# A change to a kernel

A Trainium2 kernel in raw Bass. Each change is traced through the code before it is run; then its result is given, and at the end why.

## The inputs

The reference program's inputs, by name, type and shape:

~~~text
x: float32 [4, 256, 256]
ctx_512: float32 [4, 256, 64]
L0_xattn_W0: float32 [8, 64, 32]
L0_xattn_a_self0: float32 [8, 32]
L0_xattn_a_neigh0: float32 [8, 32]
L0_xattn_b0: float32 [8, 32]
L0_xattn_W1: float32 [8, 256, 32]
L0_xattn_a_self1: float32 [8, 32]
L0_xattn_a_neigh1: float32 [8, 32]
L0_xattn_b1: float32 [8, 32]
L0_ffn_gate_w: float32 [16, 256]
L0_ffn_w_gate: float32 [16, 256, 176]
L0_ffn_w_up: float32 [16, 256, 176]
L0_ffn_w_down: float32 [16, 176, 256]
L0_ffn_sw_gate: float32 [256, 352]
L0_ffn_sw_up: float32 [256, 352]
L0_ffn_sw_down: float32 [352, 256]
L1_xattn_Wq: float32 [2048, 256]
L1_xattn_w_kc_q: float32 [16, 128, 192]
L1_xattn_w_kc_kv: float32 [16, 128, 64]
L1_xattn_W_qr: float32 [16, 192, 64]
L1_xattn_W_kr: float32 [16, 64, 64]
L1_xattn_Wo: float32 [256, 2048]
L1_ffn_w13: float32 [1408, 256]
L1_ffn_w2: float32 [256, 704]
L1_ffn_norm_w: float32 [704]
~~~

## The kernel

This version passes the check below. Parts that the changes do not touch are left out, as marked.

~~~python
from contextlib import ExitStack
import numpy as np
import concourse.bass as bass
from concourse import mybir
F32 = mybir.dt.float32
F16 = mybir.dt.float16
BF16 = mybir.dt.bfloat16
U32 = mybir.dt.uint32
ALU = mybir.AluOpType
ACT = mybir.ActivationFunctionType
AX_X = mybir.AxisListType.X
P = 128
# ... lines 13 to 15 left out
TB = S // P
KT = D // P
CD = 64
GH, GO = 8, 32
# ... lines 20 to 29 left out
def build(nc, a, out):
    ctx = ExitStack()
    with ctx:
        def sb(name, shape, dt=F32):
            return ctx.enter_context(nc.sbuf_tensor(name, shape, dt))
        def sem(name):
            return ctx.enter_context(nc.semaphore(name))
# ... lines 37 to 88 left out
        Sm = sb("Sm", [P, 2, TB, GH])
        Ri = sb("Ri", [P, TB, GH])
        rX = at([TB, GH, GO])
# ... lines 92 to 160 left out
        before = place[0]
# ... lines 162 to 197 left out
        q2 = piece([2, HID], BF16)
        yt = piece([2, D])
        weighed = piece([HID])
        is1 = sb("is1", [P, 2])
        is2 = sb("is2", [P, 2])
        fstat = sb("fstat", [P, B, 6])
        fveps = sb("fveps", [P, B, TB])
        fnow = sb("fnow", [P, 6])
        amax1 = sb("amax1", [P, 1])
        amax2 = sb("amax2", [P, 1])
        scl1 = sb("scl1", [P, 1])
        scl2 = sb("scl2", [P, 1])
        ms = sb("ms", [P, 1])
        msq = sb("msq", [P, 1])
        rms = sb("rms", [P, 1])
        unround = sb("unround", [P, 1])
        eout = nc.dram_tensor("eout", (ZROW + 1, D), F32, kind="Internal").ap()
        ld_x = sem("ld_x")
        ld_ctxT = sem("ld_ctxT")
        ld_gat = sem("ld_gat")
        ld_const = sem("ld_const")
        ld_attn = sem("ld_attn")
        ld_ffn0 = sem("ld_ffn0")
        ld_sh = sem("ld_sh")
        ld_w13 = sem("ld_w13")
        ld_kv = sem("ld_kv")
        st_out = [sem(f"st_out{g}") for g in range(2)]
        st_eout = [sem(f"st_eout{g}") for g in range(2)]
        st_z = sem("st_z")
        consts_ready = sem("consts_ready")
        abd_ready = sem("abd_ready")
        wa_mm = sem("wa_mm")
        wa_ready = sem("wa_ready")
        ctxb_ready = sem("ctxb_ready")
        nbrow_mm = sem("nbrow_mm")
        nb_split = sem("nb_split")
# ... lines 234 to 239 stand in the diff
        agg_read = sem("agg_read")
        elu_ready = sem("elu_ready")
        elu_exp = sem("elu_exp")
        h_ready = sem("h_ready")
        veps_ready = sem("veps_ready")
        rstd_ready = sem("rstd_ready")
        u_ready = sem("u_ready")
        leak_done = sem("leak_done")
        e_ready = sem("e_ready")
        exp_done = sem("exp_done")
        et_mm = sem("et_mm")
        et_evac = sem("et_evac")
        agg_mm = sem("agg_mm")
        rows_mm = sem("rows_mm")
        x1_ready = sem("x1_ready")
        xln_ready = sem("xln_ready")
        lnT_mm = sem("lnT_mm")
        lnT_evac = sem("lnT_evac")
        split_ready = sem("split_ready")
        cT_mm = sem("cT_mm")
        cT_evac = sem("cT_evac")
        dT_mm = sem("dT_mm")
        dT_evac = sem("dT_evac")
        nT_mm = sem("nT_mm")
        nT_evac = sem("nT_evac")
        c_mm = sem("c_mm")
        c_evac = sem("c_evac")
        d_mm = sem("d_mm")
        d_evac = sem("d_evac")
        n_mm = sem("n_mm")
        n_evac = sem("n_evac")
        p_mm = sem("p_mm")
        p_evac = sem("p_evac")
        logit_mm = sem("logit_mm")
        route_exp_in = sem("route_exp_in")
        route_exp = sem("route_exp")
# ... lines 276 to 345 left out
        def _(sp):
            sp.sem_inc(st_out[0], 16)
            sp.sem_inc(st_out[1], 16)
            sp.sem_inc(st_eout[0], 16)
            sp.sem_inc(st_eout[1], 16)
# ... lines 351 to 390 left out
            sp.dma_start(nwb[:, :], a["nw"].partition_broadcast(P)).then_inc(ld_w13, 16)
            sp.dma_start(w13f, a["w13T"].rearrange("(k p) n -> p k n", p=P)).then_inc(ld_w13, 16)
            sp.dma_start(w2f[:, 0:5, :], a["w2T"][0:5 * P, :].rearrange("(k p) n -> p k n", p=P),
                         ).then_inc(ld_w13, 16)
            sp.dma_start(w2f[0:HID - 5 * P, 5, :], a["w2T"][5 * P:HID, :]).then_inc(ld_w13, 16)
            sp.wait_ge(disp_mm, 8)
            sp.dma_start(swg[:, :, :], a["swg"].rearrange("(k p) n -> p k n", p=P)).then_inc(ld_sh, 16)
            sp.dma_start(swu[:, :, :], a["swu"].rearrange("(k p) n -> p k n", p=P)).then_inc(ld_sh, 16)
            with sp.Fori(0, E // NW - 1) as i:
                for f in range(NW):
                    sp.wait_ge(exo_ready, i * NW + (f + 1) + 1)
                    sp.dma_start(eout[bass.ds(i * (NW * CAP) + f * CAP, CAP), :], eoS[:, f % 2, :],
                                 ).then_inc(st_eout[f % 2], 16)
                    load_expert(i * NW + (NW + f), f)
            for f in range(NW):
                sp.wait_ge(exo_ready, E - NW + f + 1 + 1)
                sp.dma_start(eout[(E - NW + f) * CAP:(E - NW + f + 1) * CAP, :], eoS[:, f % 2, :],
                             ).then_inc(st_eout[f % 2], 16)
            with sp.Fori(0, B) as b:
                for t in range(TB):
                    sp.wait_ge(f_out, b * TB + (t + 1) + 1)
                    sp.dma_start(out[bass.ds(b * S + t * P, P), :], yt[:, t, :]).then_inc(st_out[t], 16)
            sp.wait_ge(st_out[0], 16 * B + 16)
            sp.wait_ge(st_out[1], 16 * B + 16)
            sp.wait_ge(st_eout[0], 16 * (E // 2) + 16)
            sp.wait_ge(st_eout[1], 16 * (E // 2) + 16)
            sp.wait_ge(st_z, 16)
        @block.tensor
        def _(pe):
            pe.sem_inc(agg_mm, 1)
            pe.sem_inc(et_mm, 1)
            pe.sem_inc(q_mm, 1)
            pe.sem_inc(et2_mm, 1)
            pe.sem_inc(cx_mm, 1)
            pe.sem_inc(exd_mm, 1)
            pe.sem_inc(o_mm, 1)
# ... lines 427 to 432 stand in the diff
                mm = pe.matmul(bank[0][0:CD, 0:16], w0T[:, k, :], abd[:, 0, k, :], start=k == 0, stop=k == 1)
            mm.then_inc(wa_mm, 1)
            for f in range(KT):
                for k in range(KT):
                    mm = pe.matmul(bank[1 + f][:, 0:16], w1T[:, k, f * P:(f + 1) * P], abd[:, 1, k, :],
                                   start=k == 0, stop=k == 1)
            mm.then_inc(wa_mm, 1)
            pe.wait_ge(wa_ready, 13)
            pe.wait_ge(ld_const, 16 * 4)
            def prep(p, k, j):
                l, bb = k // 2, k % 2
                nk = l + 1
                ft = [ctxb[:, bb, :]] if l == 0 else [hT[bb][:, 0, :], hT[bb][:, 1, :]]
                if j == 2:
# ... lines 447 to 456 stand in the diff
                        for i in range(nk):
                            rhs, c = ((was[l][:, i, :], GH), ((w1 if l else w0)[:, i, :], D))[j]
                            mm = pe.matmul(bk[:, t * c:(t + 1) * c], ft[i][:, t * P:(t + 1) * P], rhs,
                                           start=i == 0, stop=i == nk - 1)
                else:
                    for h in (2 * j - 4, 2 * j - 3):
                        mm = pe.matmul(bk[:, (h % 2) * S:(h % 2 + 1) * S], pick[:, h, :], parts[:, :],
                                       start=True, stop=True)
                mm.then_inc(prep_mm, 1)
            def neighbour_rows(p, k):
                l, bb = k // 2, k % 2
                if l == 0:
                    pe.wait_ge(ctxb_ready, p * 2 + (bb + 1))
# ... lines 470 to 476 stand in the diff
                mm.then_inc(nbrow_mm, 1)
            def head_transposes(p, i):
                n = p * 32 + i
                pe.wait_ge(exp_done, p * 64 + (2 * i + 2) + 1)
                pe.wait_ge(et_evac, p * 32 + max(i - 1, 0) + 1)
                for t in range(TB):
                    for m in range(TB):
                        c = m * S + t * P
                        mm = pe.transpose(bank[4 + i % 2][:, c:c + P], Ex[:, i % 2, t, m * P:(m + 1) * P], ident[:, :])
                mm.then_inc(et_mm, 1)
# ... lines 487 to 493 stand in the diff
                for m in range(TB):
                    mm = pe.matmul(bank[6 + k % 2][32 * j:32 * j + 32, (h // 4) * S:(h // 4 + 1) * S],
                                   featS[:, k % 2, m, h * GO:(h + 1) * GO], ETs[:, i % 2, m, :],
# ... lines 497 to 506 stand in the diff
                        mm = pe.transpose(bank[2][:, c:c + P],
                                          rX[:, t, 4 * g:4 * g + 4, :].rearrange("p h o -> p (h o)"), ident[:, :])
                mm.then_inc(sums_mm, 1)
            def to_rows(p, bb):
                pe.wait_ge(h_ready, p * 4 + (bb + 3))
                pe.wait_ge(lnT_evac, p * 2 + bb + 1)
                for t in range(TB):
                    for g in range(KT):
                        c = t * D + g * P
                        mm = pe.transpose(bank[3][:, c:c + P], hT[bb][:, g, t * P:(t + 1) * P], ident[:, :])
                mm.then_inc(rows_mm, 1)
            def ln_transposes(p, bb):
                pe.wait_ge(xln_ready, p * 4 + (2 * bb + 2))
                for k in range(KT):
                    for t in range(TB):
                        c = k * S + t * P
                        mm = pe.transpose(bank[3][:, c:c + P], xln[:, t, k * P:(k + 1) * P], ident[:, :])
                mm.then_inc(lnT_mm, 1)
            with pe.Fori(0, B // 2) as p:
                neighbour_rows(p, 0)
                for j in range(6):
                    prep(p, 0, j)
                for i in range(4 * GH + 1):
                    k, h = i // GH, i % GH
                    if i < 4 * GH:
# ... lines 532 to 538 stand in the diff
                            neighbour_rows(p, k + 1)
                            prep(p, k + 1, 0)
                        if h == 4:
                            prep(p, k + 1, 1)
                        if h == 5:
                            prep(p, k + 1, 2)
                        if h == 6:
                            prep(p, k + 1, 3)
                            prep(p, k + 1, 4)
                        if h == 7:
                            prep(p, k + 1, 5)
                    if k == 3 and h == 4:
                        to_rows(p, 0)
                    if i == 4 * GH:
                        ln_transposes(p, 0)
                to_rows(p, 1)
                ln_transposes(p, 1)
            pe.wait_ge(lnT_evac, B + 1)
            pe.wait_ge(ld_ffn0, 16 * 3)
            for t in range(NT):
                for k in range(KT):
                    mm = pe.matmul(bank[7][:, t * E:(t + 1) * E], xlnT[:, k, t * P:(t + 1) * P], gwT[:, k, :],
                                   start=k == 0, stop=k == 1)
            mm.then_inc(logit_mm, 1)
            pe.wait_ge(ld_attn, 16 * 6)
            for j in range(AJ):
                for h in (2 * j, 2 * j + 1):
                    mm = pe.matmul(bank[j // 2][h % 2 * CD:(h % 2 + 1) * CD, j % 2 * AQ:(j % 2 + 1) * AQ],
                                   krT[:, h, :], qrT[:, h, :], start=True, stop=True, tile_position=(0, h % 2 * CD))
                if j % 2 == 1:
                    mm.then_inc(cT_mm, 1)
            pe.wait_ge(sel_ready, 1)
            mm = pe.matmul(bank[6][:, 0:P], upper[:, :], selb[:, :, :].rearrange("p t e -> p (t e)"),
                           start=True, stop=True)
            for k in range(1, NT):
                mm = pe.matmul(bank[6][:, k * E:P], onesb[:, :], selb[:, 0:NT - k, :].rearrange("p t e -> p (t e)"),
                               start=False, stop=True, skip_group_check=True)
# ... lines 576 to 846 left out
        def _(act):
            act.sem_inc(prep_act, 1)
            act.sem_inc(sums_evac, 1)
            act.sem_inc(elu_exp, 1)
            act.sem_inc(et_evac, 1)
            act.sem_inc(lnT_evac, 1)
            act.sem_inc(exo_ready, 1)
            act.sem_inc(q_evac, 1)
            act.sem_inc(ex2_ready, 1)
            act.sem_inc(et2_act, 1)
            act.sem_inc(exp_done, 1)
            act.sem_inc(f_q2, 1)
            act.sem_inc(f_q2T, 1)
            def prep_copy(p, k, j):
                act.wait_ge(prep_mm, p * 24 + (6 * k + j + 1) + 1)
                if j == 1:
                    act.wait_ge(agg_mm, p * 32 + max(8 * (k - 1), 0) + 1)
                    dst = featS[:, k % 2, :, :].rearrange("p t d -> p (t d)")
                else:
                    act.wait_ge(leak_done, p * 64 + max(16 * (k - 1), 0) + 1)
                    dst = NB[:, k % 2, 2 * j - 4:2 * j - 2, :].rearrange("p h s -> p (h s)")
                act.activation(dst, bank[j % 4][:, :], ACT.Copy).then_inc(prep_act, 1)
            with act.Fori(0, B // 2) as p:
                act.wait_ge(ld_ctxT, 16)
                act.wait_ge(prep_mm, p * 24 + 1)
                for bb in range(2):
                    act.activation(ctxb[:, bb, :], ctxT[:, bass.ds(p * (2 * S) + bb * S, S)],
                                   ACT.Copy).then_inc(ctxb_ready, 1)
                for j in (1, 3):
                    prep_copy(p, 0, j)
                for i in range(4 * GH + 1):
                    k, h = i // GH, i % GH
                    if i < 4 * GH:
                        act.wait_ge(et_mm, p * 32 + max(i - 1, 0) + 1)
                        for t in range(TB):
                            act.wait_ge(e_ready, p * 64 + (2 * i + t + 1))
                            act.activation(Ex[:, i % 2, t, :], L[:, i % 2, t, :], ACT.Exp,
                                           bias=M[:, i % 2, t:t + 1], scale=-1.0,
                                           accum_out=Sm[:, k % 2, t, h:h + 1]).then_inc(exp_done, 1)
                    if i > 0:
                        act.wait_ge(et_mm, p * 32 + i + 1)
# ... lines 888 to 895 stand in the diff
                    if (h == 2 and i > 2) or i == 4 * GH:
# ... lines 897 to 904 stand in the diff
                        act.wait_ge(lnT_mm, p * 2 + 1)
                        act.activation(xlnT[:, :, bass.ds(p * (2 * S), S)],
                                       bank[3][:, :].rearrange("p (k s) -> p k s", k=KT),
                                       ACT.Copy).then_inc(lnT_evac, 1)
                act.wait_ge(lnT_mm, p * 2 + 2)
                act.activation(xlnT[:, :, bass.ds(p * (2 * S) + S, S)],
                               bank[3][:, :].rearrange("p (k s) -> p k s", k=KT), ACT.Copy).then_inc(lnT_evac, 1)
            act.wait_ge(route_exp_in, 1)
            act.activation(prob[:, :, :], prob[:, :, :], ACT.Exp).then_inc(route_exp, 1)
            for q in range(4):
                act.wait_ge(cT_mm, q + 1)
                act.activation(cT[:, 2 * q:2 * q + 2, :].rearrange("p j q -> p (j q)"), bank[q][:, 0:2 * AQ],
                               ACT.Copy).then_inc(cT_evac, 1)
            for q in range(4):
                act.wait_ge(c_mm, q + 1)
                act.activation(cQ[:, 2 * q:2 * q + 2, :, :].rearrange("p j t c -> p (j t c)"),
                               bank[(4, 5, 0, 1)[q]][0:96, :], ACT.Copy).then_inc(c_evac, 1)
            for q in range(2):
                act.wait_ge(dT_mm, q + 1)
                act.activation(dT[:, 4 * q:4 * q + 4, :].rearrange("p j k -> p (j k)"), bank[2 + q][:, :],
                               ACT.Copy).then_inc(dT_evac, 1)
            for q in range(2):
                act.wait_ge(d_mm, q + 1)
                act.activation(dK[:, 4 * q:4 * q + 4, :].rearrange("p j c -> p (j c)"), bank[4 + q][:, :],
                               ACT.Copy).then_inc(d_evac, 1)
            for q in range(4):
                act.wait_ge(nT_mm, q + 1)
                act.activation(nT[:, 2 * q:2 * q + 2, :].rearrange("p j d -> p (j d)"), bank[q][:, :],
                               ACT.Copy).then_inc(nT_evac, 1)
            for q in range(4):
                act.wait_ge(p_mm, q + 1)
                act.activation(Pw[:, 2 * q:2 * q + 2, :].rearrange("p j d -> p (j d)"), bank[4 + q % 2][:, :],
                               ACT.Copy).then_inc(p_evac, 1)
            for q in range(4):
                act.wait_ge(n_mm, q + 1)
                src = bank[q][:, :].rearrange("p (j t c) -> p t j c", j=2, t=2)
# ... lines 941 to 1080 left out
        def _(dve):
            dve.sem_inc(prep_dve, 1)
            dve.sem_inc(agg_read, 1)
            dve.sem_inc(x1_ready, 1)
            dve.sem_inc(x3_ready, 1)
            dve.sem_inc(et2_dve, 1)
            dve.sem_inc(exm_ready, 1)
            dve.sem_inc(cx_evac, 1)
            dve.sem_inc(f_g_ready, 1)
            dve.sem_inc(f_out, 1)
            dve.sem_inc(leak_done, 1)
            dve.sem_inc(ri2_ready, 1)
            steps = [0]
            def link(ins, base=0, alone=False):
                steps[0] += 1
                ins.then_inc(dve_step, 1)
                count = base + steps[0]
                if alone:
                    count = dve.to_reg(count)
                    dve.wait_ge(consts_ready, 1)
                dve.wait_ge(dve_step, count)
# ... lines 1102 to 1113 left out
                for t in range(TB):
                    ins = dve.tensor_scalar(dst[:, t, :], row(b, t), mv[:, t, 0:1], rstd[:, t:t + 1],
                                            ALU.subtract, ALU.mult)
                    if signal is None:
                        link(ins, base)
                    else:
                        ins.then_inc(signal, 1)
            def layernorm(b, base, veps_sem, rstd_sem, count, dst):
                layernorm_stats(b, base, veps_sem)
                layernorm_apply(b, base, rstd_sem, count, dst)
            dve.memset(unround[:, :], -ROUND).then_inc(big_ready, 1)
            dve.memset(half[:, :], -0.5).then_inc(consts_ready, 1)
            dve.memset(zrow[:, :], 0.0).then_inc(zero_ready, 1)
            for w in wan:
                dve.memset(w[:, :, :], 0.0).then_inc(zero_ready, 1)
            dve.memset(onesb[:, :], 1.0).then_inc(big_ready, 1)
            dve.memset(Lp[:, :, E:E + TOPK], BIG).then_inc(big_ready, 1)
            dve.wait_ge(ld_gat, 16 * 7)
            for l in range(2):
                for i in range(2):
                    dve.tensor_tensor(abd[:, l, :, i * GH:(i + 1) * GH], blockmask[:, :, :],
                                      acol[:, l, i, :].unsqueeze(2).to_broadcast([P, KT, GH]),
                                      ALU.mult).then_inc(abd_ready, 1)
            dve.wait_ge(ld_const, 16 * 4)
            dve.tensor_copy(identh[:, :], ident[:, :]).then_inc(big_ready, 1)
            dve.tensor_copy(upper[:, :], upperf[:, :]).then_inc(big_ready, 1)
            dve.tensor_copy(iotah[:, :], iotaf[:, :]).then_inc(big_ready, 1)
            dve.tensor_copy(pick[:, :, :], pickf[:, :].unsqueeze(2).to_broadcast([NR, GH, P])).then_inc(wa_ready, 1)
            dve.wait_ge(zero_ready, 3)
            dve.wait_ge(wa_mm, 1)
            dve.tensor_copy(was[0][:, 0, :], bank[0][0:CD, 0:GH]).then_inc(wa_ready, 1)
            for r in ROWS:
                dve.tensor_copy(wan[0][:, 0, r:r + GH], bank[0][0:CD, GH:2 * GH]).then_inc(wa_ready, 1)
            dve.wait_ge(wa_mm, 2)
            for f in range(KT):
                dve.tensor_copy(was[1][:, f, :], bank[1 + f][:, 0:GH]).then_inc(wa_ready, 1)
# ... lines 1150 to 1156 stand in the diff
                    selfp = bank[0][:, 0:TB * GH].rearrange("p (t h) -> p t h", t=TB)
                    link(dve.tensor_copy(selfS[:, k % 2, :, :], selfp), p * GAT_STEPS)
                    dve.tensor_scalar(self02[:, k % 2, :, :], selfp, 0.2, None, ALU.mult).then_inc(prep_dve, 1)
                else:
                    dve.tensor_copy(NB[:, k % 2, 2 * j - 4:2 * j - 2, :].rearrange("p h s -> p (h s)"),
                                    bank[j % 4][:, :]).then_inc(prep_dve, 1)
            def split_rows(p, k):
                dve.wait_ge(nbrow_mm, p * 4 + (k + 1))
                dve.wait_ge(prep_mm, p * 24 + 6 * k + 1)
                link(dve.tensor_copy(parts[:, :], bank[2][0:NR, 0:S]), p * GAT_STEPS)
                link(dve.tensor_tensor(rest[64:NR, :], bank[2][64:NR, 0:S], parts[64:NR, :], ALU.subtract),
                     p * GAT_STEPS)
                link(dve.tensor_copy(parts[64:NR, :], rest[64:NR, :]), p * GAT_STEPS)
                link(dve.tensor_tensor(rest[96:NR, :], rest[96:NR, :], parts[96:NR, :], ALU.subtract), p * GAT_STEPS)
                dve.tensor_copy(parts[96:NR, :], rest[96:NR, :]).then_inc(nb_split, 1)
            def elu_first(p, k):
                base = p * GAT_STEPS
                l = k // 2
                dve.wait_ge(sums_evac, p * 4 + (k + 1) + 1)
                dve.wait_ge(agg_mm, p * 32 + (8 * k + 8) + 1)
                dve.wait_ge(elu_exp, p * 4 + k + 1)
                dve.tensor_tensor(y0[:, :, :].rearrange("p g s -> p (g s)"), bank[6 + k % 2][:, :],
                                  rT[:, :, :].rearrange("p g s -> p (g s)"), ALU.mult).then_inc(agg_read, 1)
                dve.wait_ge(agg_read, p * 4 + (k + 1) + 1)
                for g in range(KT):
                    link(dve.tensor_scalar(r0[:, g, :], y0[:, g, :], bcol[:, l, g:g + 1], 0.0, ALU.add, ALU.max), base)
                link(dve.tensor_scalar(y0[:, 0, :], y0[:, 0, :], bcol[:, l, 0:1], 0.0, ALU.add, ALU.min), base)
                dve.tensor_scalar(y0[:, 1, :], y0[:, 1, :], bcol[:, l, 1:2], 0.0, ALU.add,
                                  ALU.min).then_inc(elu_ready, 1)
            def elu_last(p, k):
                dve.wait_ge(elu_exp, p * 4 + (k + 1) + 1)
                dve.scalar_tensor_tensor(hT[k % 2][:, :, :], y0[:, :, :], -1.0, r0[:, :, :], ALU.add,
                                         ALU.add).then_inc(h_ready, 1)
            def add_rows(p, bb):
                dve.wait_ge(rows_mm, p * 2 + (bb + 1))
                xb = X[:, bass.ds(p * (2 * TB) + bb * TB, TB), :].rearrange("p t d -> p (t d)")
                dve.tensor_tensor(xb, xb, bank[3][:, :], ALU.add).then_inc(x1_ready, 1)
                held = dve.to_reg(p * 2 + (bb + 1) + 1)
                dve.wait_ge(consts_ready, 1)
                dve.wait_ge(x1_ready, held)
            def keep_rows(p, bb):
                t0 = p * (2 * TB) + bb * TB
                xh = xhi[:, bass.ds(t0, TB), :]
                dve.wait_ge(xln_ready, p * 4 + (2 * bb + 2))
                link(dve.tensor_copy(xh, xln[:, :, :]), p * GAT_STEPS)
                link(dve.tensor_tensor(xlo[:, bass.ds(t0, TB), :], xln[:, :, :], xh, ALU.subtract), p * GAT_STEPS)
            def adjacency(p, bb):
                layernorm_apply(p * 2 + bb, p * GAT_STEPS, rstd_ready, p * 4 + (bb + 1), maskN[:, bb, :, :])
                link(dve.tensor_scalar(maskN[:, bb, :, :], maskN[:, bb, :, :], 1.0, -MASK, ALU.subtract,
                                       ALU.mult), p * GAT_STEPS)
            with dve.Fori(0, B // 2) as p:
                base = p * GAT_STEPS
                steps[0] = 0
                layernorm_stats(p * 2, base, veps_ready)
                split_rows(p, 0)
                prep_copy(p, 0, 0)
                prep_copy(p, 0, 2)
                adjacency(p, 0)
# ... lines 1215 to 1224 stand in the diff
                            dve.scalar_tensor_tensor(L[:, i % 2, t, :], NB[:, k % 2, h, :],
                                                     selfS[:, k % 2, t, h:h + 1], U[:, i % 4, t, :],
                                                     ALU.add, ALU.min).then_inc(leak_done, 1)
                        for t in range(TB):
                            held = dve.to_reg(p * 64 + (2 * i + t + 1) + 1)
                            dve.wait_ge(consts_ready, 1)
                            dve.wait_ge(leak_done, held)
                            dve.tensor_tensor_reduce(L[:, i % 2, t, :], L[:, i % 2, t, :], maskN[:, k % 2, t, :],
                                                     1.0, 3.4e38, ALU.add, ALU.min, M[:, i % 2, t:t + 1],
# ... lines 1234 to 1250 stand in the diff
                        prep_copy(p, k + 1, 2 * h - 10)
                    if i == 2:
                        layernorm_stats(p * 2 + 1, base, veps_ready)
                    if i == 4:
                        adjacency(p, 1)
                    if k == 3 and h == 6:
                        add_rows(p, 0)
                        layernorm_stats(p * 2, base, veps_ready)
                    if k == 3 and h == 7:
                        layernorm_apply(p * 2, base, rstd_ready, p * 4 + 3, xln, xln_ready)
                        keep_rows(p, 0)
                add_rows(p, 1)
                layernorm_stats(p * 2 + 1, base, veps_ready)
                dve.wait_ge(lnT_mm, p * 2 + 1)
                layernorm_apply(p * 2 + 1, base, rstd_ready, p * 4 + 4, xln, xln_ready)
                keep_rows(p, 1)
                assert steps[0] == GAT_STEPS, steps[0]
            dve.wait_ge(lnT_mm, B)
            base = (B // 2) * GAT_STEPS
            steps[0] = 0
            dve.wait_ge(big_ready, 6)
            dve.wait_ge(logit_mm, 1)
            link(dve.tensor_copy(Lp[:, :, 0:E], bank[7][:, 0:NT * E].rearrange("p (t e) -> p t e", t=NT)), base)
            for t in range(NT):
                link(dve.max(top8[:, t, :], Lp[:, t, :]), base)
            dve.tensor_tensor(prob[:, :, :], Lp[:, :, 0:E], top8[:, :, 4:5].to_broadcast([P, NT, E]),
                              ALU.subtract).then_inc(route_exp_in, 1)
            for t in range(NT):
                link(dve.match_replace(rep[:, t, :], top8[:, t, :], Lp[:, t, :], -BIG), base)
            link(dve.tensor_scalar(sel[:, :, :], rep[:, :, 0:E], -BIG, None, ALU.is_equal), base)
            dve.tensor_copy(selb[:, :, :], sel[:, :, :]).then_inc(sel_ready, 1)
            dve.wait_ge(route_exp, 1)
            link(dve.tensor_reduce(ssum[:, :], prob[:, :, :], AX_X, ALU.add), base)
            link(dve.reciprocal(srec[:, :], ssum[:, :]), base)
            link(dve.tensor_tensor(prob[:, :, :], prob[:, :, :], srec[:, :].unsqueeze(2).to_broadcast([P, NT, E]),
                                   ALU.mult), base)
# ... lines 1287 to 1289 left out
            link(dve.reciprocal(srec[:, :], ssum[:, :]), base)
            link(dve.tensor_tensor(wgt[:, :, :], wgt[:, :, :], srec[:, :].unsqueeze(2).to_broadcast([P, NT, E]),
# ... lines 1292 to 1297 left out
            for g in range(4):
                for t in range(NT):
                    dve.tensor_tensor(disp[:, t, 4 * g:4 * g + 4, :],
                                      iotah[:, :].unsqueeze(1).to_broadcast([P, 4, CAP]),
                                      slotv[:, t, 4 * g:4 * g + 4].unsqueeze(2).to_broadcast([P, 4, CAP]),
                                      ALU.is_equal).then_inc(disp_ready, 1)
            link(dve.tensor_tensor(key[:, :, :], rowof[:, :].unsqueeze(1).to_broadcast([P, NT, E]), rank,
# ... lines 1305 to 1310 left out
            link(dve.tensor_tensor(eq[:, :, :, :], key[:, :, :].unsqueeze(2).to_broadcast([P, NT, TOPK, E]),
                                   keytop[:, :, 0:TOPK].unsqueeze(3).to_broadcast([P, NT, TOPK, E]),
                                   ALU.is_equal), base)
            link(dve.tensor_tensor(eq[:, :, :, :], eq[:, :, :, :],
                                   wgt[:, :, :].unsqueeze(2).to_broadcast([P, NT, TOPK, E]), ALU.mult), base)
# ... lines 1316 to 1389 left out
            def att_inverse(b, j, first=False):
# ... lines 1391 to 1393 left out
                dve.reciprocal(R2[:, j % 2, :, :], S2[:, j % 2, :, :]).then_inc(ri2_ready, 1)
# ... lines 1395 to 1401 left out
            def ff_first(b, t, base):
# ... lines 1403 to 1409 left out
                link(dve.reciprocal(scl1[:, :], is1[:, t:t + 1]), base)
# ... lines 1411 to 1429 left out
            def ff_second(n, g, base):
# ... lines 1431 to 1433 left out
                link(dve.reciprocal(scl2[:, :], is2[:, g:g + 1]), base)
# ... lines 1435 to 1493 left out
            ff_largest(0, base)
            ff_second(0, 0, base)
            att_add(B - 1)
            ff_gate(1, 1, base)
            ff_first(1, 1, base)
            ff_first_integers(3, 1, base)
            ff_mean(1)
            ff_largest(1, base)
            ff_second(1, 1, base)
            dve.wait_ge(x3_ready, B + 1)
            layernorm_stats(B - 1, base, f_veps, keep_at=B - 1)
            base += steps[0]
            FF_STEPS = 27
            with dve.Fori(1, B - 1) as b:
                base3 = b * FF_STEPS + (base - FF_STEPS)
                steps[0] = 0
                for t in range(TB):
                    n = b * TB + t
                    ff_gate(n, t, base3)
                    ff_result(b * TB + (t - 2), b - 1, t)
                    ff_first(b + 1, t, base3)
                    ff_first_integers(b * TB + (t + 2), t, base3)
                    ff_mean(n)
                    ff_largest(n, base3)
                    ff_second(n, t, base3)
                assert steps[0] == FF_STEPS, steps[0]
            base += (B - 2) * FF_STEPS
            steps[0] = 0
            for n in range(NT - 2, NT):
                ff_gate(n, n % 2, base)
                ff_result(n - 2, n // 2 - 1, n % 2)
                ff_mean(n)
                ff_largest(n, base)
                ff_second(n, n % 2, base)
            for n in range(NT - 2, NT):
                ff_result(n, n // 2, n % 2)
# ... lines 1530 to 1535 stand in the diff
                k4 = kv[:, b * TB:(b + 1) * TB, :]
                d4 = kvr[:, b * TB:(b + 1) * TB, 0, :]
                t4 = kvt[:, b * TB:(b + 1) * TB, :]
                H2 = CD // 2
                pool.tensor_tensor(d4, k4, cosd[:, :, :], ALU.mult).then_inc(pool_step, 1)
                pool.tensor_tensor(t4[:, :, 0:H2], k4[:, :, H2:CD], sind[:, :, 0:H2], ALU.mult,
                                   ).then_inc(pool_step, 1)
                pool.tensor_tensor(t4[:, :, H2:CD], k4[:, :, 0:H2], sind[:, :, H2:CD], ALU.mult,
                                   ).then_inc(pool_step, 1)
                pool.wait_ge(pool_step, 5 * b + 3)
                pool.tensor_tensor(d4[:, :, 0:H2], d4[:, :, 0:H2], t4[:, :, 0:H2], ALU.subtract,
                                   ).then_inc(pool_step, 1)
                pool.tensor_tensor(d4[:, :, H2:CD], d4[:, :, H2:CD], t4[:, :, H2:CD], ALU.add,
                                   ).then_inc(pool_step, 1)
            pool.wait_ge(pool_step, 5 * B)
            pool.tensor_copy(kvr[:, :, 1, :], kvr[:, :, 0, :]).then_inc(kvr_ready, 1)
            pool.wait_ge(consts_ready, 1)
            def root(count, veps_sem, rstd_sem, src=None, dst=None):
                pool.wait_ge(veps_sem, count)
# ... lines 1555 to 1579 stand in the diff
            pool.wait_ge(disp_mm, 8)
            for part in range(3):
                y = w13p[:, part, :, :]
                pool.wait_ge(pool_step, 5 * B + part)
                pool.tensor_copy(y, w13f).then_inc(w13_part, 1)
                pool.wait_ge(w13_part, part + 1)
                if part < 2:
                    pool.tensor_tensor(w13f, w13f, y, ALU.subtract).then_inc(pool_step, 1)
            pool.wait_ge(idx_ready, 1)
            pool.wait_ge(st_eout[0], 16 * (E // 2) + 16)
            pool.wait_ge(st_eout[1], 16 * (E // 2) + 16)
            pool.wait_ge(st_z, 16)
            for t in range(NT):
                if t == 6:
                    root(1, l2_veps, l2_rstd)
                for k in range(TOPK):
                    pool.indirect_dma_start(out=gath[:, t * TOPK + k, :], out_offset=None, in_=eout[:, :],
                                            in_offset=bass.IndirectOffsetOnAxis(ap=idx[:, t, k:k + 1], axis=0),
                                            ).then_inc(g_ld[t], 16)
            def normalise(b, j):
                held = pool.to_reg(b * 8 + (j + 1) + 1)
                pool.wait_ge(consts_ready, 1)
                pool.wait_ge(ri2_ready, held)
                for t in range(TB):
                    for h in range(2):
                        pool.tensor_scalar(E2[:, j % 2, t, h, :], E2[:, j % 2, t, h, :],
                                           R2[:, j % 2, t, h:h + 1], 1.0, ALU.mult,
                                           ALU.mult).then_inc(en2_ready, 1)
            normalise(0, 0)
            normalise(0, 1)
            with pool.Fori(0, B - 1) as b:
                root(b + 2, l2_veps, l2_rstd)
                for j in range(2, AH // 2):
                    normalise(b, j)
                for j in range(2):
                    normalise(b + 1, j)
            def ff_root(b):
                root(b + 1, f_veps, f_rstd, fveps[:, b, :], fstat[:, b, 4:6])
            def ff_weigh(n, first=False):
                held = pool.to_reg(n + 1 + 1)
                pool.wait_ge(consts_ready, 1)
                pool.wait_ge(f_g_ready, held)
                if not first:
                    held = pool.to_reg(n)
                    pool.wait_ge(consts_ready, 1)
                    pool.wait_ge(f_t2, held)
# ... lines 1626 to 1639 left out
def _layouts(inp):
# ... lines 1641 to 1646 left out
    for h in range(GH):
        block[h * GO:(h + 1) * GO, h] = -1.0
# ... lines 1649 to 1692 left out
~~~

## The check

Each version is built for the chip and then run in the instruction-level simulator with its race detector on. The run must end, and the outputs must be finite and agree with the reference within bounds. A version can fail by a data race, a semaphore race, a deadlock, NaN or inf, wrong values, a read of memory that it has not written, or a refusal by the build. The simulator fills memory that was never written with NaN and refuses most reads of bytes that still belong to an earlier tile.

## Change 1, to the kernel above

~~~diff
--- before.py
+++ after.py
@@ -234,6 +234,7 @@
         prep_mm = sem("prep_mm")
         prep_act = sem("prep_act")
         prep_dve = sem("prep_dve")
+        inverse_ready = sem("inverse_ready")
         sums_ready = sem("sums_ready")
         sums_mm = sem("sums_mm")
         sums_evac = sem("sums_evac")
@@ -427,6 +428,7 @@
             pe.sem_inc(f_q2T_mm, 1)
             pe.sem_inc(f_o_mm, 1)
             pe.sem_inc(prep_mm, 1)
+            pe.sem_inc(sums_mm, 1)
             pe.wait_ge(ld_gat, 16 * 7)
             pe.wait_ge(abd_ready, 4)
             for k in range(KT):
@@ -447,10 +449,12 @@
                     pe.wait_ge(nb_split, p * 4 + (k + 1))
                 elif j == 3:
                     pe.wait_ge(lnT_evac, p * 2 + 1)
-                elif j % 2 == 0:
-                    pe.wait_ge(prep_dve, p * 12 + (k * 3 + j // 4) + 1)
+                elif j < 2:
+                    pe.wait_ge(prep_act, p * 16 + 4 * k + 1)
+                elif j == 4:
+                    pe.wait_ge(prep_dve, p * 8 + (2 * k + 1) + 1)
                 else:
-                    pe.wait_ge(prep_act, p * 12 + (k * 3 + j // 4) + 1)
+                    pe.wait_ge(prep_act, p * 16 + (4 * k + 1) + 1)
                 bk = bank[j % 4]
                 if j < 2:
                     for t in range(TB):
@@ -470,7 +474,7 @@
                 else:
                     pe.wait_ge(h_ready, p * 4 + (k - 1))
                 pe.wait_ge(sums_evac, p * 4 + max(k - 1, 0) + 1)
-                pe.wait_ge(prep_dve, p * 12 + 3 * k + 1)
+                pe.wait_ge(prep_dve, p * 8 + 2 * k + 1)
                 ft = [ctxb[:, bb, :]] if l == 0 else [hT[bb][:, 0, :], hT[bb][:, 1, :]]
                 for i in range(l + 1):
                     mm = pe.matmul(bank[2][0:NR, 0:S], wan[l][:, i, :], ft[i], start=i == 0, stop=i == l)
@@ -487,7 +491,7 @@
             def head_sum(p, i):
                 k, h = i // GH, i % GH
                 if h == 0:
-                    pe.wait_ge(prep_act, p * 12 + (3 * k + 1) + 1)
+                    pe.wait_ge(prep_act, p * 16 + (4 * k + 1) + 1)
                     pe.wait_ge(agg_read, p * 4 + max(k - 1, 0) + 1)
                 pe.wait_ge(et_evac, p * 32 + (i + 1) + 1)
                 j = h % 4
@@ -497,10 +501,10 @@
                                    start=m == 0, stop=m == 1, tile_position=(0, 32 * j))
                 mm.then_inc(agg_mm, 1)
             def spread_sums(p, k):
-                pe.wait_ge(sums_ready, p * 4 + (k + 1))
+                pe.wait_ge(sums_ready, p * 4 + (k + 1) + 1)
                 pe.wait_ge(sums_evac, p * 4 + k + 1)
                 if k < 3:
-                    pe.wait_ge(prep_dve, p * 12 + (3 * k + 5) + 1)
+                    pe.wait_ge(prep_dve, p * 8 + (2 * k + 4) + 1)
                 for g in range(KT):
                     for t in range(TB):
                         c = g * S + t * P
@@ -532,7 +536,7 @@
                         head_transposes(p, i)
                     if i > 0:
                         head_sum(p, i - 1)
-                        if h == 0:
+                        if (h == 1 and i > 1) or i == 4 * GH:
                             spread_sums(p, k - 1)
                     if k < 3 and h >= 3:
                         if h == 3:
@@ -888,8 +892,10 @@
                         act.wait_ge(agg_mm, p * 32 + max(i - 2, 0) + 1)
                         act.activation(ETs[:, (i - 1) % 2, :, :].rearrange("p t s -> p (t s)"),
                                        bank[4 + (i - 1) % 2][:, :], ACT.Copy).then_inc(et_evac, 1)
-                    if h == 0 and i > 0:
-                        act.wait_ge(sums_mm, p * 4 + k)
+                    if k < 4 and h < 2:
+                        prep_copy(p, k, 4 + h)
+                    if (h == 1 and i > 1) or i == 4 * GH:
+                        act.wait_ge(sums_mm, p * 4 + k + 1)
                         act.wait_ge(agg_read, p * 4 + (k - 1) + 1)
                         act.activation(rT[:, :, :].rearrange("p g s -> p (g s)"), bank[2][:, :],
                                        ACT.Copy).then_inc(sums_evac, 1)
@@ -897,8 +903,6 @@
                         n = k - 1
                         act.wait_ge(elu_ready, p * 4 + (n + 1))
                         act.activation(y0[:, :, :], y0[:, :, :], ACT.Exp).then_inc(elu_exp, 1)
-                    if k < 4 and h == 1:
-                        prep_copy(p, k, 5)
                     if k < 3 and h in (5, 7):
                         prep_copy(p, k + 1, h - 4)
                     if i == 4 * GH:
@@ -1150,7 +1154,7 @@
                 for r in ROWS:
                     dve.tensor_copy(wan[1][:, f, r:r + GH], bank[1 + f][:, GH:2 * GH]).then_inc(wa_ready, 1)
             dve.wait_ge(ld_x, 16)
-            GAT_STEPS = 62
+            GAT_STEPS = 58
             def prep_copy(p, k, j):
                 dve.wait_ge(prep_mm, p * 24 + (6 * k + j + 1) + 1)
                 if j == 0:
@@ -1215,10 +1219,10 @@
                 for i in range(4 * GH + 1):
                     k, h = i // GH, i % GH
                     if i < 4 * GH:
-                        if h in (0, 4):
-                            dve.wait_ge(prep_dve, p * 12 + (3 * k + 2 + h // 4) + 1)
-                        if h in (2, 6):
-                            dve.wait_ge(prep_act, p * 12 + (3 * k + 2 + h // 4) + 1)
+                        if h == 0:
+                            dve.wait_ge(prep_dve, p * 8 + (2 * k + 2) + 1)
+                        elif h % 2 == 0:
+                            dve.wait_ge(prep_act, p * 16 + (4 * k + 1 + h // 2) + 1)
                         dve.wait_ge(u_ready, p * 64 + (2 * i + 2) + 1)
                         dve.wait_ge(exp_done, p * 64 + max(2 * i - 2, 0) + 1)
                         for t in range(TB):
@@ -1234,17 +1238,12 @@
                                                      ).then_inc(e_ready, 1)
                     if h == 0 and i > 0:
                         dve.wait_ge(exp_done, p * 64 + 2 * i + 1)
-                        link(dve.reciprocal(Ri[:, :, :], Sm[:, (k - 1) % 2, :, :]), base)
-                        if k > 1:
-                            dve.wait_ge(sums_mm, p * 4 + k - 1)
-                        dve.tensor_copy(rX[:, :, :, :], Ri[:, :, :].unsqueeze(3).to_broadcast([P, TB, GH, GO]),
-                                        ).then_inc(sums_ready, 1)
+                        dve.wait_ge(sums_ready, p * 4 + (k - 1) + 1)
+                        dve.reciprocal(Ri[:, :, :], Sm[:, (k - 1) % 2, :, :]).then_inc(inverse_ready, 1)
                     if (h == 2 and i > 2) or i == 4 * GH:
                         elu_first(p, k - 1)
                     if (h == 3 and i > 3) or i == 4 * GH:
                         elu_last(p, k - 1)
-                    if k < 4 and h == 0:
-                        prep_copy(p, k, 4)
                     if k < 3 and h == 5:
                         split_rows(p, k + 1)
                     if k < 3 and h in (5, 6):
@@ -1530,6 +1529,7 @@
         @block.gpsimd
         def _(pool):
             pool.sem_inc(u_ready, 1)
+            pool.sem_inc(sums_ready, 1)
             pool.sem_inc(en2_ready, 1)
             pool.wait_ge(ld_kv, 16 * 3)
             for b in range(B):
@@ -1555,25 +1555,36 @@
                 src = veps[:, :] if src is None else src
                 dst = rstd[:, :] if dst is None else dst
                 pool.tensor_tensor(dst, src, half[:, 0:src.shape[1]], ALU.pow).then_inc(rstd_sem, 1)
+            def spread_inverses(p, k):
+                held = pool.to_reg(p * 4 + (k + 1))
+                pool.wait_ge(consts_ready, 1)
+                pool.wait_ge(inverse_ready, held)
+                pool.wait_ge(sums_mm, held)
+                pool.tensor_copy(rX[:, :, :, :], Ri[:, :, :].unsqueeze(3).to_broadcast([P, TB, GH, GO]),
+                                 ).then_inc(sums_ready, 1)
             with pool.Fori(0, B // 2) as p:
                 root(p * 4 + 1, veps_ready, rstd_ready)
                 for i in range(4 * GH):
                     k, h = i // GH, i % GH
                     if i == 4:
                         root(p * 4 + 2, veps_ready, rstd_ready)
-                    if h % 2 == 0:
-                        held = pool.to_reg(p * 12 + (3 * k + 2 + h // 4) + 1)
+                    if h == 0:
+                        held = pool.to_reg(p * 8 + (2 * k + 2) + 1)
                         pool.wait_ge(consts_ready, 1)
-                    if h in (0, 4):
                         pool.wait_ge(prep_dve, held)
-                    if h in (2, 6):
+                    elif h % 2 == 0:
+                        held = pool.to_reg(p * 16 + (4 * k + 1 + h // 2) + 1)
+                        pool.wait_ge(consts_ready, 1)
                         pool.wait_ge(prep_act, held)
+                    if k > 0 and h == 3:
+                        spread_inverses(p, k - 1)
                     held = pool.to_reg(p * 64 + 2 * max(i - 3, 0) + 1)
                     pool.wait_ge(consts_ready, 1)
                     pool.wait_ge(leak_done, held)
                     for t in range(TB):
                         pool.tensor_scalar(U[:, i % 4, t, :], NB[:, k % 2, h, :], 0.2, self02[:, k % 2, t, h:h + 1],
                                            ALU.mult, ALU.add).then_inc(u_ready, 1)
+                spread_inverses(p, 3)
                 root(p * 4 + 3, veps_ready, rstd_ready)
                 root(p * 4 + 4, veps_ready, rstd_ready)
             pool.wait_ge(ld_w13, 16 * 4)
~~~

### Trace

1. Hunks in order.
   - New semaphore `inverse_ready`.
   - PE opens `sums_mm` at 1.
   - `prep` waits: `prep_act` 16 per trip, `prep_dve` 8 per trip (banks 0 to 3).
   - `neighbour_rows`: `prep_dve` count (bank 2).
   - `head_sum`: `prep_act` count.
   - `spread_sums`: `sums_ready` and `prep_dve` counts (reads rX, writes bank 2).
   - The call to `spread_sums` moves from h==0 to h==1, and stays at i==32.
   - ACT: `prep_copy` 4 and 5 at h 0 and 1; the rT copy moves to h==1; the old j=5 line is dropped.
   - DVE: `GAT_STEPS` 62 to 58; new NB waits; the rX copy is removed, the reciprocal of Sm signals `inverse_ready`, and `prep_copy(p, k, 4)` is dropped.
   - Pool: opens `sums_ready`; `spread_inverses` writes rX from Ri at h==3 and after the head loop; new NB waits.

2. Counts of `prep_act` and `prep_dve`. ACT now copies j = 1, 3, 4, 5 for each k, so 4 per k and 16 per p; DVE copies j = 0, 2, so 8 per p. Both open at 1. NB heads 2 and 3 come from j=3, the second ACT copy: at h=2 the wait is `4 * k + 1 + h // 2` = 4k+2, plus 1. At h=4 it is 4k+3 (j=4), at h=6 it is 4k+4 (j=5). At h=0 DVE and Pool ask `prep_dve` for 2k+2, the j=2 copy. All match.

3. Bank reuse in `prep`. j=4 overwrites bank 0 and waits `prep_dve` 2k+1 (+1), the j=0 copy. j=5 overwrites bank 1 and waits `prep_act` 4k+1 (+1), the j=1 copy. j<2 waits `prep_act` 4k+1, that is, every ACT copy of group k-1, including j=4 and j=5. For `spread_sums(p, k)` with k<3, bank 2 was last read by `prep_copy(p, k+1, 2)`, which brings `prep_dve` to 2(k+1)+2 = 2k+4 (+1): the printed wait. `neighbour_rows` asks for `sums_evac` and 2k copies of `prep_dve`, which covers bank 2 again. Closed.

4. Do ACT's writes of NB race with readers? `prep_copy` on ACT waits `leak_done` `max(16 * (k - 1), 0)` +1, so every leak of group k-2 is complete, and each of those followed its Pool read through `u_ready`. Closed by that wait.

5. `GAT_STEPS`. One `link` is removed, the reciprocal's, which ran at i = 8, 16, 24, 32: four per trip. 62 - 4 = 58, as the assert demands. The removed rX copy and the `prep_copy` with j=4 held no link.

6. Is Sm or Ri overwritten early without that link? Ri is rewritten only after `sums_ready` p*4+(k-1)+1, Pool's read of the previous Ri. ACT rewrites an Sm slot only after its own `sums_mm` wait, which goes back through PE, `sums_ready`, Pool and `inverse_ready` to the reciprocal. Closed.

7. rX on Pool. `spread_inverses` waits `inverse_ready` p*4+k+1 and `sums_mm` p*4+k+1; with the opening 1, the latter means k transposes of this trip have finished reading rX. Ri and rX are SBUF (`sb("Ri", ...)`, and rX is read by PE as a moving or stationary operand), and the Trainium skill bars GpSimd only from PSUM. The operand is legal.

8. Middle trip, k=1. DVE at i=8 makes the reciprocal after `exp_done` 17. Pool handles U for heads 8, 9, 10, then at i=11 calls `spread_inverses(p, 0)`. Its U for head 10 needed `leak_done` 2*7+1, long met. PE at i=9 waits `sums_ready` 2; ACT at i=9 waits `sums_mm` 2; DVE at i=10 waits `sums_evac` 2 in `elu_first`. Nothing Pool needs up to its i=11 depends on DVE passing i=10, so this trip moves on. The same holds for k=2 and k=3.

9. Last group, p=0, k=3. `spread_inverses(p, 3)` is placed after the Pool head loop and before `root(p * 4 + 3, veps_ready, rstd_ready)`. Could DVE need that root before it produces the fourth inverse?
   - Pool after U for head 31: `held = pool.to_reg(p * 4 + (k + 1))` = 4, then `pool.wait_ge(inverse_ready, held)`.
   - DVE raises `inverse_ready` at i = 8, 16, 24 and 32. The fourth comes at i=32, under `if h == 0 and i > 0:`.
   - DVE at i=30 (k=3, h=6) runs `add_rows(p, 0)` and `layernorm_stats(p * 2, base, veps_ready)`, the third `veps_ready` signal.
   - DVE at i=31 (k=3, h=7) runs `layernorm_apply(p * 2, base, rstd_ready, p * 4 + 3, xln, xln_ready)`, which is handed the semaphore `rstd_ready` and count 3.

10. Who raises `rstd_ready` to 3? Only Pool's `root`, through `.then_inc(rstd_sem, 1)`: root 1 before the heads, root 2 at i=4, root 3 only after `spread_inverses(p, 3)`. The wait statement inside `layernorm_apply` lies in the lines left out, but its parameters `rstd_sem, count` have no other evident use, and rstd made by Pool must be waited for before `rstd[:, t:t + 1]` is read. So DVE stands at i=31 with `rstd_ready` at 2.

11. The cycle: DVE at i=31 needs root 3; Pool's root 3 stands behind the wait `inverse_ready` >= 4; the fourth increment stands at DVE i=32, behind i=31. Could Pool reach root 3 another way? Its stream is sequential, and that wait is unconditional. Could DVE reach i=32? Its stream is also sequential. Before the change Pool went directly from the heads to root 3, with no wait on DVE's i=32. The cycle closes in the first trip, p=0.

12. Do the other engines get that far? PE needs `to_rows(p, 0)` at i=28, after `h_ready` 3 from `elu_last(2)` at DVE i=27; then `rows_mm` lets DVE's `add_rows` run at i=30. PE and ACT then stop at i=32 on `sums_ready` 5 and `sums_mm` 5. No earlier race or wrong value was found on the printed lines.

13. Weighing. The counts, bank reuse and rX handover hold for the first three groups. The fault is the order of `spread_inverses(p, 3)` ahead of the third root, a mutual wait between Pool and DVE that every schedule meets in the first trip. The forecast is a hang.

Verdict before the run: it deadlocks (chance of passing: 3 in 100).

### Result

The version deadlocked.

~~~text
DeadlockException: Deadlock detected!
simulate(): machine quiescent with 7 timeline(s) still parked — deadlock:
  Core 0: PL waits for DVE, DVE waits for PL.
  The program has branches, so an instruction said to be still to come may never run.
  Core 0: PL is stuck at I-6108 (EventSemaphore, just before kernel.py:1563): inverse_ready (Sem124) is 3 and must be >= 4. DVE I-3991 (Reciprocal, kernel.py:1242) adds 1 on each pass of its loop, and DVE is stuck in that loop at I-4524; 3 more instructions would add to it.
  Core 0: DVE is stuck at I-4524 (TensorScalarPtr, kernel.py:1119): rstd_ready (Sem133) is 2 and must be >= 3. PL I-5829 (TensorTensor, kernel.py:1557) adds 1 on each pass of its loop, and PL is stuck in that loop at I-6108; 3 more instructions would add to it.
  Core 0: ACT is stuck at I-2997 (EventSemaphore, just before kernel.py:900): sums_mm (Sem126) is 4 and must be >= 5. PE I-476 (Matmult, kernel.py:511) adds 1 on each pass of its loop, and PE is stuck in that loop at I-869; 3 more instructions would add to it.
  Core 0: PE is stuck at I-869 (EventSemaphore, just before kernel.py:511): sums_ready (Sem125) is 4 and must be >= 5. PL I-5927 (TensorCopy, kernel.py:1563) adds 1 on each pass of its loop, and PL is stuck in that loop at I-6108; 3 more instructions would add to it.
  Core 0: SP is stuck at I-82 (EventSemaphore, just before kernel.py:381): rows_mm (Sem141) is 1 and must be >= 4. PE I-821 (Matmult, kernel.py:520) adds 1 on each pass of its loop, and PE is stuck in that loop at I-869; 1 more instruction would add to it.
~~~

## Trying a fix

Steps 9 to 11 found this: PL holds at `inverse_ready` 3 of 4 and DVE at `rstd_ready` 2 of 3. The third root must precede `spread_inverses(p, 3)`, which must stay before the fourth root, because DVE's `elu_first(p, 3)` needs it before that root's input.

~~~diff
--- before.py
+++ after.py
@@ -1585,6 +1585,6 @@
                         pool.tensor_scalar(U[:, i % 4, t, :], NB[:, k % 2, h, :], 0.2, self02[:, k % 2, t, h:h + 1],
                                            ALU.mult, ALU.add).then_inc(u_ready, 1)
+                root(p * 4 + 3, veps_ready, rstd_ready)
                 spread_inverses(p, 3)
-                root(p * 4 + 3, veps_ready, rstd_ready)
                 root(p * 4 + 4, veps_ready, rstd_ready)
             pool.wait_ge(ld_w13, 16 * 4)
~~~

DVE raises `veps_ready` for the third root at i=30, so Pool can answer before i=32 and then meet the fourth `inverse_ready`. Its rX copy releases PE, ACT and `elu_first(p, 3)`, which lead to the fourth root. No count changes. The remaining risk is a fault in later trips, or in memory that shares the bytes of rX, which the hang hid; the printed counts carry over between trips, so this weighs little. Chance of passing: 91 in 100.

The patched version passed the check.

The passing run confirms that the third root can run ahead of `spread_inverses(p, 3)` and that all trips end without a reported race; the patched version was not run on a chip. The patch cures the fault and keeps the whole change. It adds no wait, and the fourth inverse cannot come ahead of the third root in any case, since it comes at DVE's i=32, after the i=31 that needs that root. That `layernorm_stats` raises `veps_ready` at i=30 rests on left-out lines; the passing run bears it out, since Pool's third root waits for that count. No other printed place needs mending.

## Why change 1 failed

The deciding rule comes from the code: each engine runs its stream in order, so a `wait_ge` holds back every later increment on that engine.

Before the change DVE copied rX itself at i=32, and Pool went from the head loop straight to the third root.

A chip would hang too (not run): the Trainium skill's page on debugging hangs lists unsatisfiable semaphore waits among the causes.

The trace in hindsight. The forecast was right, by the real cause, and steps 9 to 11 decided it. Step 12's stops of PE and ACT at i=32 are borne out as well. Step 10 rested on the left-out wait inside `layernorm_apply`; the message settles it by parking DVE at I-4524, a TensorScalarPtr waiting on `rstd_ready`. Step 7 took rX to be SBUF although `at` is not printed; the patched version keeps that same Pool write, so the check accepts it.

To carry over. When work is moved to another engine and its call is put into that engine's stream, check at each call, the last one of a trip included, whether a later increment in that stream is needed by the producer before it reaches the new call's input.
